# A change to a kernel

A Trainium2 kernel in Tile for eight cores. Each change is traced through the code before it is run; then its result is given, and at the end why.

## The inputs

From the reference program:

~~~python
kernel_name = 'mk_xattn_ffn_d1_seqx_r8_f5a9f1'
~~~

The reference program's inputs, by name, type and shape, before any split over the cores:

~~~text
x: bfloat16 [16, 256, 128]
ctx_1024: bfloat16 [16, 64, 128]
L0_xattn_Wk: bfloat16 [128, 128]
L0_xattn_Wv: bfloat16 [128, 128]
L0_xattn_bv: bfloat16 [128]
L0_xattn_Wq: bfloat16 [128, 128]
L0_xattn_bq: bfloat16 [128]
L0_xattn_Wo: bfloat16 [128, 128]
L0_xattn_bo: bfloat16 [128]
L0_ffn_Wr: bfloat16 [128, 8]
L0_ffn_br: bfloat16 [8]
L0_ffn_W1: bfloat16 [8, 128, 512]
L0_ffn_b1: bfloat16 [8, 512]
L0_ffn_g1: bfloat16 [8, 512]
L0_ffn_be1: bfloat16 [8, 512]
L0_ffn_W2: bfloat16 [8, 512, 128]
L0_ffn_b2: bfloat16 [8, 128]
L0_ffn_g2: bfloat16 [8, 128]
L0_ffn_be2: bfloat16 [8, 128]
~~~

## The kernel

This version passes the check below.

~~~python
import ml_dtypes
import numpy as np
from concourse import mybir
from concourse.libnrt import (
    PhysicalAddress,
    get_dma_mask_from_physical,
    logical_to_physical_core_id,
)
BF = mybir.dt.bfloat16
F16 = mybir.dt.float16
F32 = mybir.dt.float32
U32 = mybir.dt.uint32
AF = mybir.ActivationFunctionType
ALU = mybir.AluOpType
AX = mybir.AxisListType
ET = mybir.EngineType
EPS = 1e-5
CHIP = ("core_a", "core_b", "hbm")
def input_shard_spec():
    return {"x": (CHIP, None, None), "ctx_1024": (CHIP, None, None)}
def _route(arm, src_rank, dst_rank):
    base = arm.logical - arm.logical % 8
    s = logical_to_physical_core_id(base + src_rank, arm.node_id_4, trn_type="TRN2")
    d = logical_to_physical_core_id(base + dst_rank, arm.node_id_4, trn_type="TRN2")
    return PhysicalAddress.from_phys(d, node_id=arm.node_id_4), get_dma_mask_from_physical(s, d)
def kernel(tc, ins, outs):
    nc = tc.nc
    pe, act, dve, pool, sp = nc.tensor, nc.scalar, nc.vector, nc.gpsimd, nc.sync
    W = {k: ins["L0_ffn_" + k] for k in ("Wr", "br", "W1", "b1", "g1", "be1", "W2", "b2", "g2", "be2")}
    A = {k: ins["L0_xattn_" + k] for k in ("Wk", "Wv", "bv", "Wq", "bq", "Wo", "bo")}
    blob = np.zeros((128, 128 * 3 + 12 + 512), np.float32)
    eye = np.eye(128, dtype=np.float32)
    blob[:, 0:128] = eye
    blob[:, 128:256] = eye
    blob[127, 128:256] = -1.0
    blob[:, 255] = 0.0
    blob[0, 256 + 127] = 1.0
    for j in range(4):
        blob[j, 384 + j] = 1.0
        blob[j, 388 + j] = -1.0
        blob[4 + j, 388 + j] = 1.0
        blob[j, 396 + 128 * j:524 + 128 * j] = 1.0
    cdram = nc.inline_tensor(blob.astype(ml_dtypes.bfloat16), name="consts_bf")
    sb_cm = tc.sbuf_pool(name="sb", bufs=1)
    wk_cm = tc.sbuf_pool(name="wk", bufs=2)
    ps_cm = tc.psum_pool(name="ps", bufs=1)
    with sb_cm as sb, wk_cm as wk, ps_cm as ps:
        def T(shape, dt, name):
            return sb.tile(shape, dt, name=name)
        def PS(tag, shape, dt, name):
            return ps.tile(shape, dt, name=name, tag=tag, bufs={"z": 3, "h": 2, "a": 1, "s": 1, "m": 1}[tag])
        C = T([128, 908], BF, "C")
        IB = C[:, 0:128]
        X = T([128, 2, 2, 128], BF, "X")
        CTX = T([128, 128], BF, "CTX")
        WK, WQ, WV, WO = (T([128, 128], BF, n) for n in ("WK", "WQ", "WV", "WO"))
        W1 = T([128, 8, 512], BF, "W1")
        W2 = T([128, 8, 4, 128], BF, "W2")
        W1p = T([128, 8, 512], BF, "W1p")
        W2p = T([128, 8, 4, 128], BF, "W2p")
        GBR = T([16, 512], BF, "GBR")
        BQ = T([128, 2], BF, "BQ")
        BO = T([1, 128], BF, "BO")
        BR = T([1, 8], BF, "BR")
        WR = T([128, 8], BF, "WR")
        G2R = T([8, 128], BF, "G2R")
        FR = T([12, 2, 128], BF, "FR")
        B2R = T([8, 2, 128], BF, "B2R")
        ones = T([128, 128], BF, "ones")
        dve.memset(ones[:], 1.0)
        junk = T([128, 512], BF, "junk")
        dve.memset(junk[:], 0.0)
        IH = T([128, 128], F16, "IH")
        sp.dma_start(out=X[:], in_=ins["x"][:, :, :].rearrange("b (p a) d -> p b a d", a=2))
        act.dma_start(out=WQ[:], in_=A["Wq"][:, :])
        sp.dma_start(out=C[:, 0:396], in_=cdram[:, 0:396])
        act.dma_start(out=WK[:], in_=A["Wk"][:, :])
        act.preload_act_table_set("natural_log_exp_and_others")
        sp.dma_start(out=CTX[:], in_=ins["ctx_1024"][:, :, :].rearrange("b c d -> (b c) d"))
        sp.dma_start(out=WO[:], in_=A["Wo"][:, :])
        sp.dma_start(out=WV[:], in_=A["Wv"][:, :])
        pool.dma_start(out=BQ[:, 0:1], in_=A["bq"][:].rearrange("(p o) -> p o", o=1))
        pool.dma_start(out=BO[:], in_=A["bo"][:].rearrange("(o p) -> o p", o=1))
        pool.dma_start(out=BQ[:, 1:2], in_=A["bv"][:].rearrange("(p o) -> p o", o=1))
        pool.dma_start(out=GBR[0:8, :], in_=W["g1"][:, :])
        pool.dma_start(out=GBR[8:16, :], in_=W["be1"][:, :])
        pool.dma_start(out=W1p[127:128, :, :], in_=W["b1"][:, :].rearrange("(o e) f -> o e f", o=1))
        for e in range(0, 8, 2):
            sp.dma_start(out=W1[:, e:e + 2, :], in_=W["W1"][e:e + 2, :, :].rearrange("e d f -> d e f"))
            if e == 2:
                sp.dma_start(out=W2[:, 0:2], in_=W["W2"][0:2, :, :].rearrange("e (f c) d -> f e c d", c=4))
        for e in range(2, 8, 2):
            sp.dma_start(out=W2[:, e:e + 2], in_=W["W2"][e:e + 2, :, :].rearrange("e (f c) d -> f e c d", c=4))
        pool.dma_start(out=WR[:], in_=W["Wr"][:, :])
        pool.dma_start(out=BR[:], in_=W["br"][:].rearrange("(o p) -> o p", o=1))
        pool.memset(B2R[:], 0.0)
        pool.dma_start(out=C[0:12, 396:908], in_=cdram[0:12, 396:908])
        pool.memset(FR[:], 0.0)
        pool.dma_start(out=B2R[4:8], in_=W["b2"][:, :].rearrange("(g j) d -> j g d", g=2))
        pool.dma_start(out=G2R[:], in_=W["g2"][:, :])
        pool.dma_start(out=FR[4:8], in_=W["g2"][:, :].rearrange("(g j) d -> j g d", g=2))
        pool.dma_start(out=FR[8:12], in_=W["be2"][:, :].rearrange("(g j) d -> j g d", g=2))
        iota = T([128, 8], F32, "iota")
        pool.iota(iota[:], pattern=[[1, 8]], base=0, channel_multiplier=0, allow_small_or_imprecise_dtypes=True)
        eps1 = T([128, 1], F32, "eps1")
        dve.memset(eps1[:], EPS)
        xaT = T([128, 2, 256], F16, "xaT")
        dve.memset(xaT[:], 1.0)
        xnT = T([128, 4, 128], F16, "xnT")
        dve.memset(xnT[:], 1.0)
        VO = T([128, 2, 2, 128], F16, "VO")
        dve.memset(VO[:], 0.0)
        O512 = T([128, 32], BF, "O512")
        dve.memset(O512[:], 1.0 / 512)
        O128 = T([128, 32], BF, "O128")
        dve.memset(O128[:], 1.0 / 128)
        ONEH = T([1, 128], F16, "ONEH")
        dve.memset(ONEH[:], 1.0)
        jp = PS("z", [128, 512], F32, "jp")
        def warm(n, w=512):
            for _ in range(n):
                pe.matmul(jp[:, 0:w], lhsT=junk[:, 0:128], rhs=junk[:, 0:w], start=True, stop=True)
        XA = T([128, 4, 128], F16, "XA")
        XN = T([128, 4, 128], F16, "XN")
        st1 = T([128, 4, 6], F32, "st1")
        mv1 = T([128, 4, 2], F32, "mv1")
        lv1 = T([128, 4], F32, "lv1")
        rs1 = T([128, 4], F32, "rs1")
        P = T([128, 2, 2, 64], F16, "P")
        psm = T([128, 4], F32, "psm")
        nmx = T([128, 4], F32, "nmx")
        rinv = T([128, 4], F32, "rinv")
        PT = T([128, 2, 128], F16, "PT")
        X2 = T([128, 4, 128], F32, "X2")
        st2 = T([128, 4, 6], F32, "st2")
        mv2 = T([128, 4, 2], F32, "mv2")
        lv2s = T([128, 4], F32, "lv2s")
        rs2 = T([128, 4], F32, "rs2")
        def bn(b, src, st):
            for a in range(2):
                dve.bn_stats(st[:, 2 * b + a, :], src(2 * b + a))
        def ag(b, st, mv):
            for i in (2 * b, 2 * b + 1):
                dve.bn_aggr(mv[:, i, :], st[:, i, :])
        def rstd(b, mv, lv, rs):
            r = slice(2 * b, 2 * b + 2)
            act.activation(lv[:, r], mv[:, r, 1], AF.Ln, bias=eps1[:, 0:1])
            act.activation(rs[:, r], lv[:, r], AF.Exp, scale=-0.5)
        def norm(b, out, src, mv, rs):
            for i in (2 * b, 2 * b + 1):
                dve.tensor_scalar(out[:, i, :], src(i), mv[:, i, 0:1], rs[:, i:i + 1], op0=ALU.subtract, op1=ALU.mult)
        def turn(b, src, dst):
            tp = PS("h", [128, 2, 128], F16, "tp")
            for a in range(2):
                pe.transpose(tp[:, a, :], src[:, 2 * b + a, :], IH[:])
            return lambda: act.copy(dst, tp[0:127, :, :])
        xs = lambda i: X[:, i // 2, i % 2, :]
        x2s = lambda i: X2[:, i, :]
        W1P = {}
        def prep_w1(e, tag="z"):
            w1_p = PS(tag, [128, 512], F32, "w1_p")
            pe.matmul(w1_p[:], lhsT=C[:, 128:256], rhs=W1[:, e, :], start=True, stop=True)
            return lambda: act.copy(W1p[0:127, e, :], w1_p[0:127, :])
        GB = T([128, 8, 4, 2], BF, "GB")
        def prep_gb():
            gb_p = PS("m", [128, 4, 16], BF, "gb_p")
            for c in range(4):
                pe.transpose(gb_p[:, c, :], GBR[:, c::4], IB[0:16, 0:16])
            dve.tensor_copy(GB[:].rearrange("p e c s -> p c s e"), gb_p[:].rearrange("p c (s e) -> p c s e", s=2))
        def prep_w2(e):
            pool.tensor_tensor(W2p[:, e], W2[:, e], GB[:, e, :, 0:1].broadcast_to([128, 4, 128]), op=ALU.mult)
        CDB = T([8, 2, 4, 128], BF, "CDB")
        MK = T([8, 4], F32, "MK")
        CDP, CDRP = {}, {}
        def rows_a(g):
            if g == 0:
                CDP[0] = PS("a", [128, 2, 4, 2], F32, "cd_p")
            for j in range(4):
                for c in range(4):
                    pe.matmul(CDP[0][:, g, j, :], lhsT=W2[:, 4 * g + j, c, :], rhs=GB[:, 4 * g + j, c, :], start=c == 0, stop=c == 3)
        def rows_b():
            CDc = T([128, 2, 2, 4], BF, "CDc")
            dve.tensor_copy(CDc[:].rearrange("p g s j -> p g j s"), CDP[0][:])
            CDP[1] = CDc
        def rows_c():
            CDRP[0] = PS("a", [8, 2, 128], BF, "cdr_p")
            for g in range(2):
                pe.transpose(CDRP[0][:, g, :], CDP[1][:, g].rearrange("p s j -> p (s j)"), IB)
        CDR = T([8, 2, 128], BF, "CDR")
        def rows_d():
            dve.tensor_tensor(CDR[:], CDRP[0][:], B2R[:], op=ALU.add)
        def rows_e(j):
            act.activation(CDB[:, :, j, :], CDR[:], AF.Copy, scale=MK[:, j:j + 1])
        G2T = T([128, 8], F32, "G2T")
        DG = T([128, 8, 128], BF, "DG")
        def prep_g2t():
            g2_p = PS("a", [128, 8], BF, "g2_p")
            pe.transpose(g2_p[:], G2R[:], IB[0:8, 0:8])
            dve.tensor_copy(G2T[:], g2_p[:])
        def prep_dg(e):
            pool.tensor_scalar(DG[:, e, :], IB, G2T[:, e:e + 1], None, op0=ALU.mult)
        WRp = T([128, 8], F16, "WRp")
        def prep_wr():
            wr_p = PS("m", [128, 8], F32, "wr_p")
            pe.matmul(wr_p[:], lhsT=C[:, 128:256], rhs=WR[:], start=True, stop=False)
            pe.matmul(wr_p[:], lhsT=C[0:1, 256:384], rhs=BR[0:1, :], start=False, stop=True)
            dve.tensor_copy(WRp[:], wr_p[:])
        LG = T([128, 4, 8], F32, "LG")
        mx8 = T([128, 4, 8], F32, "mx8")
        ix8 = T([128, 4, 8], U32, "ix8")
        ixf = T([128, 4, 2], F32, "ixf")
        dl = T([128, 4], F32, "dl")
        ex = T([128, 4], F32, "ex")
        gk = T([128, 4, 2], F32, "gk")
        exq = T([128, 4], F32, "exq")
        geq = T([128, 4, 2, 8], F32, "geq")
        gate = T([128, 4, 8], F32, "gate")
        CM = T([128, 2, 2, 2, 12], BF, "CM")
        gte = T([128, 4, 2, 8], F32, "gte")
        def router(part):
            if part == 0:
                lg_p = PS("m", [128, 4, 8], F32, "lg_p")
                for i in range(4):
                    pe.matmul(lg_p[:, i, :], lhsT=xnT[:, i, :], rhs=WRp[:], start=True, stop=True)
                dve.tensor_copy(LG[:], lg_p[:])
            elif part == 1:
                for i in range(4):
                    dve.max(mx8[:, i, :], LG[:, i, :])
                for i in range(4):
                    dve.max_index(ix8[:, i, :], mx8[:, i, :], LG[:, i, :])
                dve.tensor_tensor(dl[:], mx8[:, :, 1], mx8[:, :, 0], op=ALU.subtract)
                dve.tensor_copy(ixf[:], ix8[:, :, 0:2])
                act.activation(ex[:], dl[:], AF.Exp)
            elif part == 2:
                dve.tensor_tensor(geq[:], iota[:].rearrange("p (a k e) -> p a k e", a=1, k=1).broadcast_to([128, 4, 2, 8]), ixf[:].rearrange("p a (k e) -> p a k e", e=1).broadcast_to([128, 4, 2, 8]), op=ALU.is_equal)
                dve.tensor_scalar(exq[:], ex[:], 1.0, None, op0=ALU.add)
            elif part == 3:
                dve.reciprocal(gk[:, :, 0], exq[:])
            elif part == 4:
                dve.tensor_tensor(gk[:, :, 1], gk[:, :, 0], ex[:], op=ALU.mult)
            elif part == 5:
                dve.tensor_tensor(gte[:], geq[:], gk[:].rearrange("p a (k e) -> p a k e", e=1).broadcast_to([128, 4, 2, 8]), op=ALU.mult)
            elif part == 6:
                dve.tensor_tensor(gate[:], gte[:, :, 0, :], gte[:, :, 1, :], op=ALU.add)
            else:
                for g in range(2):
                    dve.tensor_copy(CM[:, :, g, :, 8:12], gate[:, :, 4 * g:4 * g + 4].rearrange("p (b a) e -> p b a e", b=2))
        OUT = T([128, 2, 2, 128], BF, "OUT")
        RCV = T([128, 7, 2, 256], BF, "RCV")
        H, HQ, Z, ST, ACC, WW, WWQ, VEE, R1, R2, S2, MSB, PR, GC = ({} for _ in range(14))
        def mm1(i, hc):
            b, e = i // 8, i % 8
            xr = xnT[:, 2 * b:2 * b + 2, :].rearrange("p a t -> p (a t)")
            if hc == 0:
                H[i] = wk.tile([128, 4, 256], BF, name="H", bufs=4)
                HQ[i] = wk.tile([128, 4, 256], BF, name="HQ", bufs=4)
            hp = PS("h", [128, 2, 256], F32, "hp")
            for k in range(2):
                pe.matmul(hp[:, k, :], lhsT=W1p[:, e, 2 * hc + k::4], rhs=xr, start=True, stop=True)
            act.activation(H[i][:, 2 * hc:2 * hc + 2, :], hp[:], AF.Relu)
        def sq(i, hc):
            hs = slice(2 * hc, 2 * hc + 2)
            eng = pool if hc == 0 and i >= 9 and i < 15 else dve
            eng.tensor_tensor(HQ[i][:, hs, :], H[i][:, hs, :], H[i][:, hs, :], op=ALU.mult)
        def mm2(i):
            g, j, e = i // 4, i % 4, i % 8
            if j % 2 == 0:
                Z[g, j // 2] = PS("z", [128, 2, 256], F32, "zt")
            z = Z[g, j // 2]
            for c in range(4):
                pe.matmul(z[:, j % 2, :], lhsT=W2p[:, e, c, :], rhs=H[i][:, c, :], start=c == 0 and j % 2 == 0, stop=False)
        def stat(i):
            g, j = i // 4, i % 4
            if j == 0:
                ST[g] = PS("s", [128, 2, 2, 4, 32], F32, "st")
            for s, src in ((0, H[i]), (1, HQ[i])):
                for t in range(2):
                    for c in ((0, 1, 2, 3) if s == 0 else (2, 3, 0, 1)):
                        pe.matmul(ST[g][:, t, s, j, :], lhsT=src[:, c, 128 * t:128 * t + 128], rhs=O512[:], start=c == (0, 2)[s], stop=c == (3, 1)[s])
        def s1a(g):
            st = ST[g][:, :, :, :, 0]
            MSB[g] = wk.tile([128, 2, 8], BF, name="MSb")
            msq = wk.tile([128, 2, 4], F32, name="msq")
            ve = wk.tile([128, 2, 4], F32, name="ve")
            lv = wk.tile([128, 2, 4], F32, name="lv")
            VEE[g] = wk.tile([128, 2, 4], F32, name="vee")
            m = wk.tile([128, 2, 4], F32, name="m")
            dve.tensor_copy(m[:], st[:, :, 0, :])
            dve.tensor_tensor(msq[:], m[:], m[:], op=ALU.mult)
            dve.scalar_tensor_tensor(ve[:], st[:, :, 1, :], EPS, msq[:], op0=ALU.add, op1=ALU.subtract)
            dve.tensor_scalar(ve[:], ve[:], EPS, None, op0=ALU.max)
            S1[g] = m, ve, lv
        S1 = {}
        def s1c(g):
            m, ve, lv = S1[g]
            act.activation(lv[:], ve[:], AF.Ln)
            act.activation(MSB[g][:, :, 4:8], lv[:], AF.Exp, scale=0.5)
            dve.tensor_copy(MSB[g][:, :, 0:4], m[:])
            dve.tensor_scalar(VEE[g][:], ve[:], EPS, None, op0=ALU.mult)
        def s1b(g):
            r1_p = PS("m", [8, 2, 128], BF, "r1_p")
            for t in range(2):
                pe.transpose(r1_p[:, t, :], MSB[g][:, t, :], IB)
            R1[g] = wk.tile([8, 256], BF, name="R1")
            dve.tensor_copy(R1[g][:], r1_p[:].rearrange("p t d -> p (t d)"))
        def s2u(g, k):
            for j in (2 * k, 2 * k + 1):
                pe.matmul(Z[g, k][:, j % 2, :], lhsT=CDB[:, g % 2, j, :], rhs=R1[g][:], start=False, stop=j % 2 == 1)
        def s2a(g, k, e1=act, e2=dve):
            if k == 0:
                WW[g] = wk.tile([128, 4, 256], BF, name="WW")
                WWQ[g] = wk.tile([128, 4, 256], BF, name="WWQ")
            ks = slice(2 * k, 2 * k + 2)
            if e1 is act:
                act.activation(WW[g][:, ks, :], Z[g, k][:], AF.Relu)
            else:
                dve.tensor_scalar(WW[g][:, ks, :], Z[g, k][:], 0.0, None, op0=ALU.max)
            if e2 is act:
                act.activation(WWQ[g][:, ks, :], WW[g][:, ks, :], AF.Square)
            else:
                e2.tensor_tensor(WWQ[g][:, ks, :], WW[g][:, ks, :], WW[g][:, ks, :], op=ALU.mult)
        def s2b(g):
            S2[g] = PS("m", [128, 2, 2, 4, 32], F32, "s2")
            for j in range(4):
                for s, src in ((0, WW[g]), (1, WWQ[g])):
                    for t in range(2):
                        pe.matmul(S2[g][:, t, s, j, :], lhsT=src[:, j, 128 * t:128 * t + 128], rhs=O128[:], start=True, stop=True)
        LV2, MU2 = {}, {}
        def s2c(g):
            s2 = S2[g][:, :, :, :, 0]
            msq2 = wk.tile([128, 2, 4], F32, name="msq2")
            v2 = wk.tile([128, 2, 4], F32, name="v2")
            LV2[g] = wk.tile([128, 2, 4], F32, name="lv2")
            MU2[g] = wk.tile([128, 2, 4], F32, name="mu2")
            dve.tensor_copy(MU2[g][:], s2[:, :, 0, :])
            dve.tensor_tensor(msq2[:], MU2[g][:], MU2[g][:], op=ALU.mult)
            dve.tensor_tensor(v2[:], s2[:, :, 1, :], msq2[:], op=ALU.subtract)
            dve.scalar_tensor_tensor(v2[:], v2[:], 0.0, VEE[g][:], op0=ALU.max, op1=ALU.add)
            V2[g] = v2
        V2 = {}
        def s2l(g):
            act.activation(LV2[g][:], V2[g][:], AF.Ln)
            act.activation(LV2[g][:], LV2[g][:], AF.Exp, scale=-0.5)
        def s2d(g):
            b, gg = g // 2, g % 2
            cm = CM[:, b, gg]
            gsl = gate[:, 2 * b:2 * b + 2, 4 * gg:4 * gg + 4]
            dve.tensor_tensor(cm[:, :, 0:4], LV2[g][:], gsl, op=ALU.mult)
            dve.scalar_tensor_tensor(cm[:, :, 4:8], cm[:, :, 0:4], -1.0, MU2[g][:], op0=ALU.mult, op1=ALU.mult)
        def s2e(g):
            r2_p = PS("m", [12, 2, 128], BF, "r2_p")
            for t in range(2):
                pe.transpose(r2_p[:, t, :], CM[:, g // 2, g % 2, t, :], IB)
            R2[g] = wk.tile([12, 256], BF, name="R2")
            dve.tensor_copy(R2[g][:], r2_p[:].rearrange("p t d -> p (t d)"))
        def s3a(g, k, tag="m"):
            if k == 0:
                PR[g] = wk.tile([128, 4, 256], BF, name="PR")
            gc = PS(tag, [128, 2, 256], F32, "gc")
            for kk in range(2):
                pe.matmul(gc[:, kk, :], lhsT=C[0:12, 396 + 128 * (2 * k + kk):524 + 128 * (2 * k + kk)], rhs=R2[g][:], start=True, stop=True)
            ks = slice(2 * k, 2 * k + 2)
            dve.tensor_tensor(PR[g][:, ks, :], gc[:], WW[g][:, ks, :], op=ALU.mult)
        def s3b(g, k):
            gg, b = g % 2, g // 2
            if k == 0:
                if gg == 0:
                    ACC[b] = PS("a", [128, 2, 128], F32, "acc")
                for t in range(2):
                    pe.matmul(ACC[b][:, t, :], lhsT=R2[g][:, 128 * t:128 * t + 128], rhs=FR[:, gg, :], start=gg == 0 and t == 0, stop=False)
            for t in range(2):
                for j in (2 * k, 2 * k + 1):
                    pe.matmul(ACC[b][:, t, :], lhsT=PR[g][:, j, 128 * t:128 * t + 128], rhs=DG[:, 4 * gg + j, :], start=False, stop=gg == 1 and j == 3 and t == 1)
            if gg == 1 and k == 1:
                dve.tensor_tensor(OUT[:, b], ACC[b][:], X2[:, 2 * b:2 * b + 2, :], op=ALU.add)
        def nmax(b, t_p):
            dve.tensor_reduce(nmx[:, 2 * b:2 * b + 2], t_p[:], axis=AX.X, op=ALU.max, negate=True)
        def expo(b, t_p):
            for a in range(2):
                i = 2 * b + a
                act.activation(P[:, b, a, :], t_p[:, a, :], AF.Exp, bias=nmx[:, i:i + 1], accum_out=psm[:, i:i + 1])
        def scores(b, tag):
            t_p = PS(tag, [128, 2, 64], F32, "t_p")
            for a in range(2):
                pe.matmul(t_p[:, a, :], lhsT=xaT[:, b, 128 * a:128 * a + 128], rhs=MQ[:, 64 * b:64 * b + 64], start=True, stop=True)
            return t_p
        def ptrans(b):
            pt_p = PS("h", [128, 128], F16, "pt_p")
            pe.transpose(pt_p[:], P[:, b].rearrange("p a k -> p (a k)"), IH[:])
            dve.tensor_copy(PT[:, b, :], pt_p[:])
            dve.reciprocal(rinv[:, 2 * b:2 * b + 2], psm[:, 2 * b:2 * b + 2])
        def attend(b):
            o_p = PS("s", [128, 2, 128], F32, "o_p")
            pe.matmul(o_p[:], lhsT=PT[:, b, :], rhs=VO[:, b], start=True, stop=True)
            for a in range(2):
                i = 2 * b + a
                dve.scalar_tensor_tensor(X2[:, i, :], o_p[:, a, :], rinv[:, i:i + 1], X[:, b, a, :], op0=ALU.mult, op1=ALU.add)
        with tc.manual_schedule(engines={ET.PE, ET.Activation, ET.DVE, ET.Pool}):
            warm(6)
            bn(0, xs, st1)
            ag(0, st1, mv1)
            rstd(0, mv1, lv1, rs1)
            WQC = T([128, 128], F16, "WQC")
            dve.tensor_tensor(WQC[:, 0:127], WQ[:, 0:127], WQ[:, 127:128].broadcast_to([128, 127]), op=ALU.subtract)
            dve.bn_stats(st1[:, 2, :], X[:, 1, 0, :])
            dve.tensor_copy(IH[:], IB)
            dve.tensor_copy(WQC[:, 127:128], BQ[:, 0:1])
            norm(0, XA, xs, mv1, rs1)
            gt_p = PS("m", [128, 128], F32, "gt_p")
            pe.matmul(gt_p[:], lhsT=WK[:], rhs=WQC[:], start=True, stop=True)
            cT_p = PS("a", [128, 128], BF, "cT_p")
            pe.transpose(cT_p[:], CTX[:], IB)
            wo_p = PS("s", [128, 128], BF, "wo_p")
            pe.transpose(wo_p[:], WO[:], IB)
            GT = T([128, 128], F16, "GT")
            act.mul(GT[:], gt_p[:], float(1.0 / np.sqrt(128.0)))
            cdup = T([128, 2, 2, 64], BF, "cdup")
            act.copy(cdup[:], cT_p[:].rearrange("p (b o k) -> p b o k", b=2, o=1).broadcast_to([128, 2, 2, 64]))
            woT = T([128, 128], BF, "woT")
            dve.tensor_copy(woT[:], wo_p[:])
            x0 = turn(0, XA, xaT[0:127, 0, :].rearrange("p (a t) -> p a t", a=2))
            x0()
            m_p = PS("m", [128, 128], F32, "m_p")
            pe.matmul(m_p[:], lhsT=GT[:], rhs=cdup[:, :, 0, :], start=True, stop=True)
            dve.bn_stats(st1[:, 3, :], X[:, 1, 1, :])
            MQ = T([128, 128], F16, "MQ")
            dve.tensor_copy(MQ[:], m_p[:])
            hv_p = PS("h", [128, 128], F32, "hv_p")
            pe.matmul(hv_p[:], lhsT=WV[:], rhs=woT[:], start=True, stop=True)
            HV = T([128, 128], F16, "HV")
            act.copy(HV[:], hv_p[:])
            ag(1, st1, mv1)
            t0 = scores(0, "s")
            nmax(0, t0)
            rstd(1, mv1, lv1, rs1)
            vo_p = PS("a", [128, 2, 128], F32, "vo_p")
            for b in range(2):
                pe.matmul(vo_p[:, b, :], lhsT=cdup[:, b].rearrange("p a k -> p (a k)"), rhs=HV[:], start=True, stop=False)
                pe.matmul(vo_p[:, b, :], lhsT=ones[0:1, :], rhs=BO[0:1, :], start=False, stop=False)
                pe.matmul(vo_p[:, b, :], lhsT=BQ[:, 1:2].broadcast_to([128, 128]), rhs=woT[:], start=False, stop=True)
            expo(0, t0)
            norm(1, XA, xs, mv1, rs1)
            dve.tensor_copy(VO[0:64, :, 0, :], vo_p[0:64, :, :])
            dve.tensor_copy(VO[64:128, :, 1, :], vo_p[64:128, :, :])
            ptrans(0)
            w0 = prep_w1(0)
            w0()
            attend(0)
            x1 = turn(1, XA, xaT[0:127, 1, :].rearrange("p (a t) -> p a t", a=2))
            x1()
            w1 = prep_w1(1)
            w1()
            bn(0, x2s, st2)
            ag(0, st2, mv2)
            rstd(0, mv2, lv2s, rs2)
            dve.tensor_copy(MK[:], C[0:8, 388:392])
            w2 = prep_w1(2)
            prep_gb()
            w2()
            t1 = scores(1, "m")
            norm(0, XN, x2s, mv2, rs2)
            warm(1)
            nmax(1, t1)
            n0 = turn(0, XN, xnT[0:127, 0:2, :])
            n0()
            prep_w2(0)
            prep_w2(1)
            w3 = prep_w1(3, "a")
            for i in range(17):
                q, r = i // 4, i % 4
                if q >= 1 and r == 1:
                    s1a(q - 1)
                if i < 16:
                    mm1(i, 0)
                    sq(i, 0)
                    mm1(i, 1)
                if i == 0:
                    w3()
                    expo(1, t1)
                if i == 1:
                    ptrans(1)
                if 1 <= i < 5:
                    prep_w1(3 + i, "a")()
                if i == 2:
                    bn(1, x2s, st2)
                    ag(1, st2, mv2)
                    rstd(1, mv2, lv2s, rs2)
                    prep_wr()
                if i == 3:
                    n1 = turn(1, XN, xnT[0:127, 2:4, :])
                    n1()
                if 2 <= i < 8:
                    prep_w2(i)
                if i == 3:
                    prep_g2t()
                if i == 7:
                    for e in range(8):
                        prep_dg(e)
                if i == 4:
                    router(0)
                if i == 5:
                    router(1)
                if q >= 1 and r == 1:
                    s1c(q - 1)
                if q >= 2 and r == 1:
                    s3a(q - 2, 1)
                if q >= 1 and r == 3:
                    s2b(q - 1)
                    s2c(q - 1)
                    s2l(q - 1)
                if i == 6:
                    router(2)
                    router(3)
                if i < 16:
                    sq(i, 1)
                if i == 1:
                    attend(1)
                if i == 2:
                    norm(1, XN, x2s, mv2, rs2)
                if i == 6:
                    for part in (4, 5, 6, 7):
                        router(part)
                if i == 16:
                    s2e(2)
                    mm2(15)
                    stat(15)
                    s3a(2, 0)
                    break
                if i >= 1:
                    mm2(i - 1)
                if q >= 1 and r == 2:
                    s2u(q - 1, 0)
                    s2a(q - 1, 0)
                    s2u(q - 1, 1)
                    s2a(q - 1, 1)
                if q >= 2 and r == 0:
                    s2e(q - 2)
                if q >= 2 and r == 1:
                    s3b(q - 2, 0)
                if i == 5:
                    rows_c()
                    rows_d()
                    for j in range(4):
                        rows_e(j)
                if i >= 1:
                    stat(i - 1)
                if q >= 2 and r == 0:
                    s3a(q - 2, 0)
                if q >= 2 and r == 1:
                    s3b(q - 2, 1)
                if i == 4:
                    rows_a(0)
                    rows_a(1)
                    rows_b()
                if q >= 1 and r == 1:
                    s1b(q - 1)
                if q >= 1 and r == 3:
                    s2d(q - 1)
            s1a(3)
            s1c(3)
            s3b(2, 0)
            s1b(3)
            s3a(2, 1)
            s2u(3, 0)
            s2u(3, 1)
            s2a(3, 0, act, dve)
            s2a(3, 1, dve, act)
            s3b(2, 1)
            s2b(3)
            s2c(3)
            s2l(3)
            s2d(3)
            s2e(3)
            s3a(3, 0)
            s3a(3, 1, "h")
            s3b(3, 0)
            s3b(3, 1)
        o = outs[0][:, :, :].rearrange("(r b) (p a) d -> p r b (a d)", b=2, a=2)
        n_in = None
        with tc.collective(replica_groups=[list(range(8))], shared_outs=[RCV[:]], sems=1) as cc:
            (recv,) = cc.sems
            for arm in tc.SwitchCoreId([ET.Pool, ET.SP], n=256):
                rank = arm.logical % 8
                if rank:
                    pa, mask = _route(arm, rank, 0)
                    cc.remote_dma(RCV[:, rank - 1], OUT[:].rearrange("p b a d -> p b (a d)"), remote_sem=recv, pid=pa.pnc, routing_id=pa.rid, dma_engine_mask=mask)
                else:
                    total = sum(_route(arm, r, 0)[1].bit_count() for r in range(1, 8))
                    cc.wait_entry_barrier(synchronizes=[RCV[:]])
                    cc.wait_inc(recv, total, acquire=[RCV[:]])
                    sp.dma_start(out=o[:, 0], in_=OUT[:].rearrange("p b a d -> p b (a d)"))
                    sp.dma_start(out=o[:, 1:8], in_=RCV[:])
~~~

## The check

Each version is built for the chip and then run in the instruction-level simulator with its race detector on. The run must end, and the outputs must be finite and agree with the reference within bounds. A version can fail by a data race, a semaphore race, a deadlock, NaN or inf, wrong values, a read of memory that it has not written, or a refusal by the build. The simulator fills memory that was never written with NaN and refuses most reads of bytes that still belong to an earlier tile. Tile gives a tile its slot at its first write; tiles of one tag take their slots in the order in which the code first writes them, while other ready work may be reordered; a deadlock over slots is found when the kernel is built.

## Change 1, to the kernel above

~~~diff
--- before.py
+++ after.py
@@ -64,7 +64,7 @@
         BR = T([1, 8], BF, "BR")
         WR = T([128, 8], BF, "WR")
         G2R = T([8, 128], BF, "G2R")
-        FR = T([12, 2, 128], BF, "FR")
+        FR = T([128, 2, 128], BF, "FR")
         B2R = T([8, 2, 128], BF, "B2R")
         ones = T([128, 128], BF, "ones")
         dve.memset(ones[:], 1.0)
@@ -94,7 +94,7 @@
         pool.dma_start(out=WR[:], in_=W["Wr"][:, :])
         pool.dma_start(out=BR[:], in_=W["br"][:].rearrange("(o p) -> o p", o=1))
         pool.memset(B2R[:], 0.0)
-        pool.dma_start(out=C[0:12, 396:908], in_=cdram[0:12, 396:908])
+        pool.dma_start(out=C[:, 396:908], in_=cdram[:, 396:908])
         pool.memset(FR[:], 0.0)
         pool.dma_start(out=B2R[4:8], in_=W["b2"][:, :].rearrange("(g j) d -> j g d", g=2))
         pool.dma_start(out=G2R[:], in_=W["g2"][:, :])
@@ -149,8 +149,8 @@
         def norm(b, out, src, mv, rs):
             for i in (2 * b, 2 * b + 1):
                 dve.tensor_scalar(out[:, i, :], src(i), mv[:, i, 0:1], rs[:, i:i + 1], op0=ALU.subtract, op1=ALU.mult)
-        def turn(b, src, dst):
-            tp = PS("h", [128, 2, 128], F16, "tp")
+        def turn(b, src, dst, tag="h"):
+            tp = PS(tag, [128, 2, 128], F16, "tp")
             for a in range(2):
                 pe.transpose(tp[:, a, :], src[:, 2 * b + a, :], IH[:])
             return lambda: act.copy(dst, tp[0:127, :, :])
@@ -160,7 +160,7 @@
         def prep_w1(e, tag="z"):
             w1_p = PS(tag, [128, 512], F32, "w1_p")
             pe.matmul(w1_p[:], lhsT=C[:, 128:256], rhs=W1[:, e, :], start=True, stop=True)
-            return lambda: act.copy(W1p[0:127, e, :], w1_p[0:127, :])
+            return lambda eng=act.copy: eng(W1p[0:127, e, :], w1_p[0:127, :])
         GB = T([128, 8, 4, 2], BF, "GB")
         def prep_gb():
             gb_p = PS("m", [128, 4, 16], BF, "gb_p")
@@ -169,32 +169,30 @@
             dve.tensor_copy(GB[:].rearrange("p e c s -> p c s e"), gb_p[:].rearrange("p c (s e) -> p c s e", s=2))
         def prep_w2(e):
             pool.tensor_tensor(W2p[:, e], W2[:, e], GB[:, e, :, 0:1].broadcast_to([128, 4, 128]), op=ALU.mult)
-        CDB = T([8, 2, 4, 128], BF, "CDB")
+        CDB = T([128, 2, 4, 128], BF, "CDB")
+        MSP = [T([128, 2, 128], BF, f"MSP{k}") for k in range(2)]
         MK = T([8, 4], F32, "MK")
-        CDP, CDRP = {}, {}
+        CDRP = {}
+        CDc = T([128, 2, 2, 4], BF, "CDc")
         def rows_a(g):
-            if g == 0:
-                CDP[0] = PS("a", [128, 2, 4, 2], F32, "cd_p")
+            cd_p = PS("a", [128, 4, 2], F32, "cd_p")
             for j in range(4):
                 for c in range(4):
-                    pe.matmul(CDP[0][:, g, j, :], lhsT=W2[:, 4 * g + j, c, :], rhs=GB[:, 4 * g + j, c, :], start=c == 0, stop=c == 3)
-        def rows_b():
-            CDc = T([128, 2, 2, 4], BF, "CDc")
-            dve.tensor_copy(CDc[:].rearrange("p g s j -> p g j s"), CDP[0][:])
-            CDP[1] = CDc
+                    pe.matmul(cd_p[:, j, :], lhsT=W2[:, 4 * g + j, c, :], rhs=GB[:, 4 * g + j, c, :], start=c == 0, stop=c == 3)
+            dve.tensor_copy(CDc[:, g].rearrange("p s j -> p j s"), cd_p[:])
         def rows_c():
             CDRP[0] = PS("a", [8, 2, 128], BF, "cdr_p")
             for g in range(2):
-                pe.transpose(CDRP[0][:, g, :], CDP[1][:, g].rearrange("p s j -> p (s j)"), IB)
+                pe.transpose(CDRP[0][:, g, :], CDc[:, g].rearrange("p s j -> p (s j)"), IB)
         CDR = T([8, 2, 128], BF, "CDR")
         def rows_d():
             dve.tensor_tensor(CDR[:], CDRP[0][:], B2R[:], op=ALU.add)
         def rows_e(j):
-            act.activation(CDB[:, :, j, :], CDR[:], AF.Copy, scale=MK[:, j:j + 1])
+            dve.tensor_scalar(CDB[0:8, :, j, :], CDR[:], MK[:, j:j + 1], None, op0=ALU.mult)
         G2T = T([128, 8], F32, "G2T")
         DG = T([128, 8, 128], BF, "DG")
         def prep_g2t():
-            g2_p = PS("a", [128, 8], BF, "g2_p")
+            g2_p = PS("m", [128, 8], BF, "g2_p")
             pe.transpose(g2_p[:], G2R[:], IB[0:8, 0:8])
             dve.tensor_copy(G2T[:], g2_p[:])
         def prep_dg(e):
@@ -215,7 +213,7 @@
         exq = T([128, 4], F32, "exq")
         geq = T([128, 4, 2, 8], F32, "geq")
         gate = T([128, 4, 8], F32, "gate")
-        CM = T([128, 2, 2, 2, 12], BF, "CM")
+        CM = T([128, 2, 2, 2, 128], BF, "CM")
         gte = T([128, 4, 2, 8], F32, "gte")
         def router(part):
             if part == 0:
@@ -230,8 +228,8 @@
                     dve.max_index(ix8[:, i, :], mx8[:, i, :], LG[:, i, :])
                 dve.tensor_tensor(dl[:], mx8[:, :, 1], mx8[:, :, 0], op=ALU.subtract)
                 dve.tensor_copy(ixf[:], ix8[:, :, 0:2])
+            elif part == 2:
                 act.activation(ex[:], dl[:], AF.Exp)
-            elif part == 2:
                 dve.tensor_tensor(geq[:], iota[:].rearrange("p (a k e) -> p a k e", a=1, k=1).broadcast_to([128, 4, 2, 8]), ixf[:].rearrange("p a (k e) -> p a k e", e=1).broadcast_to([128, 4, 2, 8]), op=ALU.is_equal)
                 dve.tensor_scalar(exq[:], ex[:], 1.0, None, op0=ALU.add)
             elif part == 3:
@@ -260,7 +258,7 @@
             act.activation(H[i][:, 2 * hc:2 * hc + 2, :], hp[:], AF.Relu)
         def sq(i, hc):
             hs = slice(2 * hc, 2 * hc + 2)
-            eng = pool if hc == 0 and i >= 9 and i < 15 else dve
+            eng = pool if hc == 0 and 3 <= i < 15 else dve
             eng.tensor_tensor(HQ[i][:, hs, :], H[i][:, hs, :], H[i][:, hs, :], op=ALU.mult)
         def mm2(i):
             g, j, e = i // 4, i % 4, i % 8
@@ -279,7 +277,7 @@
                         pe.matmul(ST[g][:, t, s, j, :], lhsT=src[:, c, 128 * t:128 * t + 128], rhs=O512[:], start=c == (0, 2)[s], stop=c == (3, 1)[s])
         def s1a(g):
             st = ST[g][:, :, :, :, 0]
-            MSB[g] = wk.tile([128, 2, 8], BF, name="MSb")
+            MSB[g] = MSP[g % 2]
             msq = wk.tile([128, 2, 4], F32, name="msq")
             ve = wk.tile([128, 2, 4], F32, name="ve")
             lv = wk.tile([128, 2, 4], F32, name="lv")
@@ -298,10 +296,10 @@
             dve.tensor_copy(MSB[g][:, :, 0:4], m[:])
             dve.tensor_scalar(VEE[g][:], ve[:], EPS, None, op0=ALU.mult)
         def s1b(g):
-            r1_p = PS("m", [8, 2, 128], BF, "r1_p")
+            r1_p = PS("m", [128, 2, 128], BF, "r1_p")
             for t in range(2):
                 pe.transpose(r1_p[:, t, :], MSB[g][:, t, :], IB)
-            R1[g] = wk.tile([8, 256], BF, name="R1")
+            R1[g] = wk.tile([128, 256], BF, name="R1")
             dve.tensor_copy(R1[g][:], r1_p[:].rearrange("p t d -> p (t d)"))
         def s2u(g, k):
             for j in (2 * k, 2 * k + 1):
@@ -348,17 +346,17 @@
             dve.tensor_tensor(cm[:, :, 0:4], LV2[g][:], gsl, op=ALU.mult)
             dve.scalar_tensor_tensor(cm[:, :, 4:8], cm[:, :, 0:4], -1.0, MU2[g][:], op0=ALU.mult, op1=ALU.mult)
         def s2e(g):
-            r2_p = PS("m", [12, 2, 128], BF, "r2_p")
+            r2_p = PS("m", [128, 2, 128], BF, "r2_p")
             for t in range(2):
                 pe.transpose(r2_p[:, t, :], CM[:, g // 2, g % 2, t, :], IB)
-            R2[g] = wk.tile([12, 256], BF, name="R2")
+            R2[g] = wk.tile([128, 256], BF, name="R2")
             dve.tensor_copy(R2[g][:], r2_p[:].rearrange("p t d -> p (t d)"))
         def s3a(g, k, tag="m"):
             if k == 0:
                 PR[g] = wk.tile([128, 4, 256], BF, name="PR")
             gc = PS(tag, [128, 2, 256], F32, "gc")
             for kk in range(2):
-                pe.matmul(gc[:, kk, :], lhsT=C[0:12, 396 + 128 * (2 * k + kk):524 + 128 * (2 * k + kk)], rhs=R2[g][:], start=True, stop=True)
+                pe.matmul(gc[:, kk, :], lhsT=C[:, 396 + 128 * (2 * k + kk):524 + 128 * (2 * k + kk)], rhs=R2[g][:], start=True, stop=True)
             ks = slice(2 * k, 2 * k + 2)
             dve.tensor_tensor(PR[g][:, ks, :], gc[:], WW[g][:, ks, :], op=ALU.mult)
         def s3b(g, k):
@@ -384,13 +382,13 @@
             for a in range(2):
                 pe.matmul(t_p[:, a, :], lhsT=xaT[:, b, 128 * a:128 * a + 128], rhs=MQ[:, 64 * b:64 * b + 64], start=True, stop=True)
             return t_p
-        def ptrans(b):
-            pt_p = PS("h", [128, 128], F16, "pt_p")
+        def ptrans(b, tag="h"):
+            pt_p = PS(tag, [128, 128], F16, "pt_p")
             pe.transpose(pt_p[:], P[:, b].rearrange("p a k -> p (a k)"), IH[:])
             dve.tensor_copy(PT[:, b, :], pt_p[:])
             dve.reciprocal(rinv[:, 2 * b:2 * b + 2], psm[:, 2 * b:2 * b + 2])
-        def attend(b):
-            o_p = PS("s", [128, 2, 128], F32, "o_p")
+        def attend(b, tag="s"):
+            o_p = PS(tag, [128, 2, 128], F32, "o_p")
             pe.matmul(o_p[:], lhsT=PT[:, b, :], rhs=VO[:, b], start=True, stop=True)
             for a in range(2):
                 i = 2 * b + a
@@ -466,6 +464,9 @@
             prep_w2(0)
             prep_w2(1)
             w3 = prep_w1(3, "a")
+            w3(dve.tensor_copy)
+            for z0 in (MSP[0], MSP[1], CDB, CM):
+                pool.memset(z0[:], 0.0)
             for i in range(17):
                 q, r = i // 4, i % 4
                 if q >= 1 and r == 1:
@@ -474,99 +475,99 @@
                     mm1(i, 0)
                     sq(i, 0)
                     mm1(i, 1)
-                if i == 0:
-                    w3()
-                    expo(1, t1)
-                if i == 1:
-                    ptrans(1)
+                    if i == 0:
+                        expo(1, t1)
+                    if q >= 1 and r == 1:
+                        s1c(q - 1)
+                    if q >= 1 and r == 2:
+                        s1b(q - 1)
+                    if q >= 2 and r == 0:
+                        s2l(q - 2)
+                    if i == 4:
+                        n1 = turn(1, XN, xnT[0:127, 2:4, :], "m")
+                    if i == 3:
+                        norm(1, XN, x2s, mv2, rs2)
+                    sq(i, 1)
                 if 1 <= i < 5:
-                    prep_w1(3 + i, "a")()
+                    prep_w1(3 + i, "a")(dve.tensor_copy)
+                if i == 4:
+                    n1()
+                if 2 <= i < 8:
+                    prep_w2(i)
+                if 4 <= i < 8:
+                    prep_dg(2 * i - 8)
+                    prep_dg(2 * i - 7)
                 if i == 2:
+                    attend(1, "m")
                     bn(1, x2s, st2)
                     ag(1, st2, mv2)
                     rstd(1, mv2, lv2s, rs2)
-                    prep_wr()
-                if i == 3:
-                    n1 = turn(1, XN, xnT[0:127, 2:4, :])
-                    n1()
-                if 2 <= i < 8:
-                    prep_w2(i)
-                if i == 3:
-                    prep_g2t()
-                if i == 7:
-                    for e in range(8):
-                        prep_dg(e)
-                if i == 4:
-                    router(0)
-                if i == 5:
-                    router(1)
-                if q >= 1 and r == 1:
-                    s1c(q - 1)
-                if q >= 2 and r == 1:
-                    s3a(q - 2, 1)
-                if q >= 1 and r == 3:
-                    s2b(q - 1)
-                    s2c(q - 1)
-                    s2l(q - 1)
                 if i == 6:
                     router(2)
                     router(3)
-                if i < 16:
-                    sq(i, 1)
-                if i == 1:
-                    attend(1)
-                if i == 2:
-                    norm(1, XN, x2s, mv2, rs2)
-                if i == 6:
+                if i == 7:
                     for part in (4, 5, 6, 7):
                         router(part)
+                if 8 <= i < 16 and r == 0:
+                    s2d(q - 2)
+                if q >= 2 and r == 1:
+                    s2e(q - 2)
                 if i == 16:
-                    s2e(2)
-                    mm2(15)
-                    stat(15)
-                    s3a(2, 0)
                     break
+                if q >= 2 and r == 3:
+                    s3b(q - 2, 1)
                 if i >= 1:
                     mm2(i - 1)
+                if q >= 2 and r == 1:
+                    s3a(q - 2, 0)
+                if q >= 2 and r == 2:
+                    s3b(q - 2, 0)
+                if i == 1:
+                    ptrans(1, "m")
+                if i == 3:
+                    prep_wr()
+                if i == 5:
+                    router(0)
+                if i >= 1:
+                    stat(i - 1)
+                if i == 5:
+                    router(1)
+                if q >= 2 and r == 1:
+                    s3a(q - 2, 1)
+                if i == 3:
+                    prep_g2t()
+                if 2 <= i < 4:
+                    rows_a(i - 2)
+                if i == 4:
+                    rows_c()
+                    rows_d()
+                    for j in range(4):
+                        rows_e(j)
                 if q >= 1 and r == 2:
                     s2u(q - 1, 0)
                     s2a(q - 1, 0)
                     s2u(q - 1, 1)
                     s2a(q - 1, 1)
-                if q >= 2 and r == 0:
-                    s2e(q - 2)
-                if q >= 2 and r == 1:
-                    s3b(q - 2, 0)
-                if i == 5:
-                    rows_c()
-                    rows_d()
-                    for j in range(4):
-                        rows_e(j)
-                if i >= 1:
-                    stat(i - 1)
-                if q >= 2 and r == 0:
-                    s3a(q - 2, 0)
-                if q >= 2 and r == 1:
-                    s3b(q - 2, 1)
-                if i == 4:
-                    rows_a(0)
-                    rows_a(1)
-                    rows_b()
-                if q >= 1 and r == 1:
-                    s1b(q - 1)
                 if q >= 1 and r == 3:
-                    s2d(q - 1)
+                    s2b(q - 1)
+                    s2c(q - 1)
+            mm2(15)
+            stat(15)
+            s2l(2)
             s1a(3)
+            s2d(2)
             s1c(3)
-            s3b(2, 0)
+            s2e(2)
+            s3a(2, 0)
             s1b(3)
-            s3a(2, 1)
             s2u(3, 0)
             s2u(3, 1)
             s2a(3, 0, act, dve)
             s2a(3, 1, dve, act)
+            s3a(2, 1)
+            s2b(3)
+            s3b(2, 0)
             s3b(2, 1)
-            s2b(3)
             s2c(3)
             s2l(3)
             s2d(3)
~~~

### Trace

1. The hunks in diff order.
   - `FR` becomes [128, 2, 128], and `C[:, 396:908]` is loaded on all partitions.
   - `turn` takes a tag, and the lambda of `prep_w1` takes an engine function.
   - `CDB` gets 128 partitions. `MSP[0..1]` replaces the `wk` tile "MSb". `CDc` moves out to a fixed tile, and `rows_a` uses one "a" tile per g.
   - `rows_e` moves to DVE, and `g2_p` moves from tag "a" to "m".
   - `CM` widens to 128 columns. The `Exp` of the router moves from part 1 to part 2. `sq` uses Pool for 3 <= i < 15.
   - `r1_p`, `R1`, `r2_p`, `R2` and the `lhsT` of `s3a` grow to 128 partitions.
   - `ptrans` and `attend` take tags.
   - Four Pool memsets are added before the loop. The loop body and the tail are reordered.

2. Zero tails of `CM` and `R2`. `s2e` transposes `CM[:, g // 2, g % 2, t, :]`, now 128 columns wide. Columns 0:8 come from `s2d` and 8:12 from router part 7. Who writes 12:128? `pool.memset(z0[:], 0.0)` covers all of `CM` before the loop, while part 7 first writes at i=7. So `R2` rows 12..127 are exact zeros. Their partners are finite: `pool.memset(FR[:], 0.0)` covers 128 rows ahead of the three row DMAs, and `C[:, 396:908]` comes from a blob built with `np.zeros` with width 384+12+512 = 908. Zero times finite adds nothing.

3. Zero tails of `MSP` and `CDB`. `s1c` writes columns 0:4 and 4:8 of `MSP[g % 2]`, and the memset covers the other 120. `R1` therefore has rows 8..127 at zero. `CDB[0:8, :, j, :]` is written by `rows_e` for j=0..3 at i=4, after the Pool memset. Reuse: `s1c(2)` rewrites `MSP[0]` at i=13, while `s1b(0)` read it at i=6. Both accesses name the same tile, so Tile draws the write-after-read. No unwritten byte enters `s2u`.

4. Operand legality. `dve.tensor_scalar(CDB[0:8, :, j, :], CDR[:], MK[:, j:j + 1], ...)` has 8-partition operands that start at partition 0, all in SBUF, with an fp32 [8,1] scalar, which VectorE accepts. `eng(W1p[0:127, e, :], w1_p[0:127, :])` with `dve.tensor_copy` reads PSUM into SBUF bf16. The extra Pool work in `sq` touches only `H` and `HQ`, both in SBUF; the Trainium skill's PSUM page bars GpSimd from PSUM alone. The `CM` memset has four free dims of 2,2,2,128, contiguous, which fit the four-dim layout. `r1_p` takes 2*128*2 = 512 bytes, under a 2 KiB bank. The SBUF growth is about 3 KiB on a far from full memory.

5. Tag "m", one slot. Could a tile be first written while an earlier one still has readers later in the code?
   - `t1` is read by `nmax` before the loop and by `expo(1, t1)` at i=0. The next tile is `pt_p` at i=1, copied there.
   - Then come `o_p` at i=2, read by the two DVE ops of `attend`, and `wr_p` and `g2_p` at i=3, each copied inside its function.
   - At i=4 `n1 = turn(..., "m")` is followed by `n1()`, and only `prep_w1(7, "a")` uses PSUM between them.
   - `lg_p` is at i=5, `r1_p` at i=6, and `S2[0]` at i=7 with `s2c(0)` next.
   - At i=9: `r2_p`, `gc`, `gc`. At i=10: `r1_p`.
   - Tail: `r2_p`, `gc`, `r1_p`, `gc`, `S2[3]`, then `r2_p` and `gc`. Between `s2b(3)` and `s2c(3)` only `s3b(2, *)` runs, on "a".
   
   Every release precedes the next first write.

6. Tag "a", one slot. `w3(dve.tensor_copy)` now empties its tile before the loop. Trip 2 has `w1_p` for e=5 and then `cd_p`; trip 3 has e=6 and then `cd_p`; trip 4 has e=7 and then `cdr_p`, read by `rows_d`. `ACC[0]` opens at i=10 with `s3b(0, 0)`, continues at i=11 and 14, and closes at i=15 with `s3b(1, 1)` and its DVE add. `ACC[1]` opens in the tail. No other "a" tile falls between, so this too stays a straight chain.

7. Tags "z" and "s". `Z[0,0]`, `Z[0,1]` and `Z[1,0]` are opened at i=1, 3, 5. `Z[1,1]` opens at i=7, after `s2a(0, *)` at i=6 freed two slots. `Z[2,1]` at i=11 needs a slot freed by `s2a(1, *)` at i=10; `Z[3,0]` (i=13) takes another freed there, and `Z[3,1]` (i=15) follows `s2a(2, *)` at i=14. For "s", `attend(1)` has left. `ST[0]` fills over i=1..4, and `s1a(0)` reads it at the head of i=5, before `stat(4)` opens `ST[1]`. `s1a(3)` comes after `stat(15)`. Does any engine wait on later code? The dependencies and slot releases traced here all point backwards in code order, so the per-engine orders cannot form a cycle.

8. Producers before consumers, early trips.
   - `W1p`: trips 1..4 prepare e=4..7, and `mm1(4)` is at i=4.
   - `W2p`: `prep_w2(2)` is at i=2, and `mm2(2)` at i=3.
   - `attend(1)` at i=2 has `PT` and `rinv` from i=1. Its statistics come in the same trip, `norm(1, XN...)` follows at i=3, and `n1()` writes `xnT[0:127, 2:4]` at i=4. The first readers are `router(0)` at i=5 and `mm1(8)`.
   - `G2T` is written at i=3. `prep_dg` at i=4..7 covers 2i-8 and 2i-7, which is 0..7, and `DG` is first read at i=10.
   - `rows_a(0)` and `rows_a(1)` at i=2 and 3 fill both halves of `CDc`, which `rows_c` reads at i=4. `CDc[:, g]` rearranged is [128,4,2], equal to `cd_p`.

9. Router and group pipeline. `ex` is now written in part 2 ahead of `exq`, which is its first reader. Parts 4..7 run at i=7, and `s2d(0)` at i=8 reads `gate`. For g=0: `s1a`/`s1c` at i=5, `s1b`/`s2u`/`s2a` at i=6, `s2b`/`s2c` at i=7, `s2l`/`s2d` at i=8, `s2e`/`s3a` at i=9, `s3b` at i=10 and 11. g=1 is four trips later. For g=2, `s2c(2)` is at i=15, and i=16 reaches `break` with nothing skipped: the tail holds `mm2(15)`, `stat(15)`, `s2l(2)`, `s2d(2)`, `s2e(2)` and both `s3a`/`s3b` halves. No stage is lost or doubled.

10. Rotating `wk` buffers. `WW[2]` at i=14 reuses `WW[0]`, last read by `s3a(0, 1)` at i=9. `WW[3]` reuses `WW[1]`, last read at i=13. `PR[2]` follows the end of `PR[0]` at i=11, and `PR[3]` that of `PR[1]` at i=15. `R2[2]` follows `s3b(0, 0)` at i=10. `MU2[3]` is written after `s2d(1)` at i=12. `H` and `HQ` have four buffers for a life of two trips.

11. Accumulation flags. Each `cd_p` group finishes before the next `start`; the Trainium skill says such a start clears bits and keeps data, so the earlier columns survive. `ACC` still starts once, at `gg == 0 and t == 0`, with k=0 before k=1. `Z` closes through `s2u` after all its `mm2` calls: `mm2(3)` is at i=4 and `s2u(0)` at i=6.

12. Weighing. No fault was met in shapes, slots, zero fill or order. The riskiest new access is the full-width contraction over `R2` and `R1`, where one unwritten column would bring NaN. It is closed by `for z0 in (MSP[0], MSP[1], CDB, CM): pool.memset(z0[:], 0.0)` together with `pool.memset(FR[:], 0.0)` and the full `C` load. The forecast is a pass.

Verdict before the run: it passes the check (chance of passing: 92 in 100).

### Result

The version passed the check.

## Why change 1 passed

A near version read memory that it had not written, or went out of bounds:

~~~text
concourse.bass_interp.WorkerFailure: Worker process crashed during simulation: 1 (exit code 1), 2 (exit code 1), 3 (exit code 1), 4 (exit code 1), 5 (exit code 1), 6 (exit code 1), 7 (exit code 1), 8 (exit code 1)
Worker 1 raised RuntimeError: Attempt to read data for sbuf tensor lv2_1175 (id: 152) accessed memory that's potentially conflicting with
- lv2_749 (line 331, id: 108)
(The other workers' errors are in this exception's `raised`, and on stderr.)
~~~

From that version to this one:

~~~diff
--- before.py
+++ after.py
@@ -509,5 +509,5 @@
                     for part in (4, 5, 6, 7):
                         router(part)
-                if q >= 2 and r == 0:
+                if 8 <= i < 16 and r == 0:
                     s2d(q - 2)
                 if q >= 2 and r == 1:
~~~

The tightest place is the seam between the loop and the tail for group 2. `s2c(2)` creates `LV2[2]` at i=15, but only `s2l` writes it. In the loop `s2l(q - 2)` stands inside `if i < 16:`, so at i=16 it does not run and `s2l(2)` waits for the tail. `s2d` reads `LV2[g][:]`, and its call stands outside that block and before `break`. The bound in `if 8 <= i < 16 and r == 0:` keeps i=16 out, so `s2d(2)` runs only in the tail, after `s2l(2)`.

The near version has `if q >= 2 and r == 0:` there. At i=16, q=4 and r=0, so it calls `s2d(2)` before any write of `LV2[2]`. The message names a read of `lv2_1175` that conflicts with `lv2_749`. These are likely the tiles of groups 2 and 0: `wk` has two buffers, so group 2 takes group 0's slot.

The rule is the check's own: the simulator refuses most reads of bytes that still belong to an earlier tile, and it refused this one. The tail's second `s2d(2)` would rewrite columns 0:8 of that `CM` block before `s2e(2)`, so on a chip the early read would likely leave no trace (not run).

The trace in hindsight. The forecast was right. Step 9 decided it: it walked `s2l`/`s2d` trip by trip and placed both for group 2 in the tail, with "No stage is lost or doubled". That recounts correctly, but the guard that makes it true, `8 <= i < 16`, was not quoted, nor was `s2l`'s place under `if i < 16:`. Step 10 lists the reuse of `WW`, `PR`, `R2` and `MU2` but not of `LV2`, the tile of the near version's message. Step 12 named the zero fill as the riskiest access; the near run points to the loop's last trip instead. Step 2 miscounts: after `pool.memset(FR[:], 0.0)` two row DMAs write `FR`, into rows 4:8 and 8:12, not three; its conclusion stands. The pass settles, for this check, the doubts on zero columns, on the single slots of tags "m" and "a", and on the order of the tail.

To carry over. When a software pipeline is re-staged and its last trip ends in `break`, evaluate each guard at that trip and check that a stage which still fires there does not read a tile whose writer is guarded out and runs only in the tail.
